# A change to a kernel

A Trainium2 kernel in Tile for eight cores. Each change is traced through the code before it is run; then its result is given, and at the end why.

## The inputs

From the reference program:

~~~python
kernel_name = 'mk_conv_preact_d2_conv_nchw64_8ecc4f'
_drawn_inputs = setup_float32
def setup_float32(seed: int = 0):
    np.random.seed(seed)
    _w = jnp.asarray
    def _rec_inputs():
        import jax
        import jax.numpy as jnp
        _gk = jax.random.key(0)
        x = -0.000125 + 0.9999 * jax.random.normal(jax.random.fold_in(_gk, 1), (8, 64, 256, 256), jnp.float32)
        return x
    x = _rec_inputs()
    def _L0_conv_setup():
        import jax, jax.numpy as jnp
        import numpy as np
        from jax import lax
        KERNEL = 3
        STRIDE = 1
        PADDING = 1
        DILATION = 1
        key = jax.random.key(0)
        k1, k2, k3, k4, k5 = jax.random.split(key, 5)
        B, C, H, W = (8, 64, 256, 256)
        x = jax.random.normal(k1, (B, C, H, W), dtype=jnp.float32)
        depthwise_weights = jax.random.normal(k2, (C, 1, KERNEL, KERNEL), dtype=jnp.float32)
        pointwise_weights = jax.random.normal(k3, (C, C, 1, 1), dtype=jnp.float32)
        attention_weights = jax.random.normal(k4, (C, C), dtype=jnp.float32)
        global_attention_weight = jax.random.normal(k5, (C, C), dtype=jnp.float32)
        return {'x': x, 'depthwise_weights': depthwise_weights, 'pointwise_weights': pointwise_weights, 'attention_weights': attention_weights, 'global_attention_weight': global_attention_weight}
    _L0_conv_all = _L0_conv_setup()
    _L0_conv_in = {k: v for k, v in _L0_conv_all.items() if k in ('depthwise_weights', 'pointwise_weights', 'attention_weights', 'global_attention_weight', )}
    del _L0_conv_all
    def _L1_conv_setup():
        import jax, jax.numpy as jnp
        import numpy as np
        from jax import lax
        B, CIN, COUT, K, H, W = (32, 64, 64, 3, 160, 160)
        STRIDE, PAD = (1, 1)
        key = jax.random.key(0)
        kx, kw = jax.random.split(key)
        x = jax.random.normal(kx, (B, CIN, H, W), dtype=jnp.float32)
        fan_in, fan_out = (CIN * K * K, COUT * K * K)
        std = float(np.sqrt(2.0 / (fan_in + fan_out)))
        w = jax.random.normal(kw, (COUT, CIN, K, K), dtype=jnp.float32) * std
        return {'x': x, 'w': w}
    _L1_conv_all = _L1_conv_setup()
    _L1_conv_in = {k: v for k, v in _L1_conv_all.items() if k in ('w', )}
    del _L1_conv_all
    return {
        "x": x,
        "L0_conv_depthwise_weights": _L0_conv_in["depthwise_weights"],
        "L0_conv_pointwise_weights": _L0_conv_in["pointwise_weights"],
        "L0_conv_attention_weights": _L0_conv_in["attention_weights"],
        "L0_conv_global_attention_weight": _L0_conv_in["global_attention_weight"],
        "L1_conv_w": _L1_conv_in["w"],
    }
def setup_float32(seed=0):
    import zlib
    import numpy as np
    out = dict(_drawn_inputs(seed))
    spreads = {}
    factors = {}
    for name, (base, spread) in spreads.items():
        noise = np.random.default_rng([zlib.crc32(name.encode()), seed]).standard_normal(out[name].shape)
        drawn = base * np.exp(spread * noise) if base else spread * noise
        out[name] = jnp.asarray(drawn.astype(out[name].dtype))
    for name, factor in factors.items():
        out[name] = (out[name] * factor).astype(out[name].dtype)
    return out
def setup_inputs():
    return {k: jnp.asarray(v).astype(jnp.bfloat16) for k, v in setup_float32(0).items()}
~~~

## The kernel

This version passes the check below.

~~~python
from contextlib import ExitStack
import numpy as np
from concourse import mybir
import concourse.bass as bass
from concourse.libnrt import PhysicalAddress, logical_to_physical_core_id
from concourse.kernels.custom_comms.operand import get_peer_info
BF = mybir.dt.bfloat16
F16 = mybir.dt.float16
F32 = mybir.dt.float32
ET = mybir.EngineType
ALU = mybir.AluOpType
ACT = mybir.ActivationFunctionType
AX = mybir.AxisListType
NPIX = 65536
U = 4
ALL8 = [list(range(8))]
def input_shard_spec():
    return {}
def _peer(arm):
    base = arm.logical - arm.logical % 8
    dst = PhysicalAddress.from_phys(logical_to_physical_core_id(base, arm.node_id_4))
    return get_peer_info(PhysicalAddress.from_phys(int(arm) % 128), dst)
def _const_table():
    t = np.zeros((128, 470), np.float32)
    p = np.arange(128)
    t[p, p] = 1.0
    t[:, 128:256] = (p[:, None] // 2 == p[None, :] // 2) * (0.5 / NPIX)
    t[:64, 342:470] = (p[:64, None] // 2 == (p[None, :] % 64) // 2) * 0.5
    sel = np.zeros((10, 11), np.float32)
    for ky in range(3):
        for kx in range(3):
            k = ky * 3 + kx
            sel[0, k] = 1
            if ky == 0:
                sel[5, k] = -1
            if ky == 2:
                sel[4, k] = -1
            if kx == 0:
                sel[3, k] = -1
            if kx == 2:
                sel[2, k] = -1
            if ky != 1 and kx != 1:
                sel[{(0, 0): 9, (0, 2): 8, (2, 0): 7, (2, 2): 6}[(ky, kx)], k] = 1
            t[:, 256 + k] = (256 - (ky != 1)) * (256 - (kx != 1)) / NPIX
    sel[0, 9] = 1
    sel[1, 10] = 1
    t[:64, 265] = 1
    t[64:, 266] = 1
    t[:80, 267:278] = np.tile(sel, (8, 1))
    t[p, 278 + p % 64] = 1
    return t
def _core_table():
    t = np.zeros((8, 128, 10), np.float32)
    for r in range(8):
        t[r, :, 0] = t[r, :, 2] = t[r, :, 3] = r == 0
        t[r, :, 1] = t[r, :, 4] = t[r, :, 5] = r == 7
        t[r, :, 6] = r != 0
        t[r, :, 7] = r != 7
        t[r, :, 8] = 1
        t[r, :, 9] = 1
        if r == 0:
            t[r, :64, 8] = 0
        if r == 7:
            t[r, 64:, 9] = 0
    return t
def kernel(tc, ins, outs):
    nc = tc.nc
    x, out = ins["x"], outs[0]
    ctab = nc.inline_tensor(_const_table(), name="ctab")
    mtab = nc.inline_tensor(_core_table(), name="mtab")
    pid = nc.sync.partition_id()
    row0 = nc.sync.snap(pid * 32)
    rtop = nc.sync.snap(((pid + 7) & 7) * 32 + 30)
    rbot = nc.sync.snap(((pid + 1) & 7) * 32)
    pid_a = nc.scalar.partition_id()
    dep = mybir.DependencyInfo(mybir.DependencyClass.Sync, mybir.DependencyReason.DATA)
    with (
        tc.sbuf_pool(name="keep", bufs=1) as kp,
        tc.sbuf_pool(name="small", bufs=2) as sp,
        tc.sbuf_pool(name="sgn", bufs=2) as gp,
        tc.sbuf_pool(name="x1p", bufs=3) as x1p,
        tc.sbuf_pool(name="op", bufs=3) as op,
        tc.psum_pool(name="ps1", bufs=2) as ps1,
        tc.psum_pool(name="ps2", bufs=2) as ps2,
        ExitStack() as stack,
        tc.manual_schedule(engines={ET.PE, ET.Activation, ET.DVE, ET.SP}),
    ):
        def small_ps(name):
            return ps1.tile([128, 2, 512], F32, name=name, tag="c1")
        X = [kp.tile([128, 36, 256], BF, name=f"x{u}") for u in range(U)]
        def load_x(u, chunks):
            xb = x[2 * u:2 * u + 2].rearrange("b c y w -> (b c) y w")
            n = 32 // chunks
            ld = []
            for c in range(chunks):
                ld.append(nc.sync.dma_start(out=X[u][:, 2 + n * c:2 + n * c + n, :], in_=xb[:, bass.ds(row0 + n * c, n), :]))
            ld.append(nc.sync.dma_start(out=X[u][:, 0:2, :], in_=xb[:, bass.ds(rtop, 2), :]))
            ld.append(nc.sync.dma_start(out=X[u][:, 34:36, :], in_=xb[:, bass.ds(rbot, 2), :]))
            return ld
        CT = kp.tile([128, 470], F32, name="CT")
        MK = kp.tile([128, 10], F32, name="MK")
        junk_v = kp.tile([128, 2048], BF, name="junk_v")
        junk_a = kp.tile([128, 2048], BF, name="junk_a")
        W1 = kp.tile([128, 9, 64], F16, name="W1")
        W2 = kp.tile([128, 9, 64], F16, name="W2")
        ID16 = kp.tile([128, 64], F16, name="ID16")
        WC32 = kp.tile([128, 64], F32, name="WC32")
        wp_cm = tc.sbuf_pool(name="setup", bufs=1)
        wp = wp_cm.__enter__()
        AG = wp.tile([64, 2, 64], BF, name="AG")
        PB = wp.tile([64, 64], BF, name="PB")
        DWB = wp.tile([128, 9], BF, name="DWB")
        WB = wp.tile([64, 576], BF, name="WB")
        warm = wp.tile([1, 1], F32, name="warm")
        nc.gpsimd.memset(warm[:], 0.0)
        nc.scalar.dma_start(out=AG[:, 0, :], in_=ins["L0_conv_attention_weights"][:, :])
        nc.scalar.dma_start(out=AG[:, 1, :], in_=ins["L0_conv_global_attention_weight"][:, :])
        nc.scalar.dma_start(out=PB[:], in_=ins["L0_conv_pointwise_weights"].rearrange("k c a b -> k (c a b)"))
        nc.scalar.activation(out=warm[:], in_=warm[:], func=ACT.Exp)
        dwv = ins["L0_conv_depthwise_weights"].rearrange("c o a b -> c (o a b)")
        nc.sync.dma_start(out=CT[:], in_=ctab[:, :])
        load_x(0, 4)
        nc.sync.dma_start(out=MK[:], in_=mtab[bass.ds(pid, 1), :, :].rearrange("o p f -> (o p) f"))
        nc.sync.dma_start(out=DWB[0:64, :], in_=dwv)
        nc.sync.dma_start(out=DWB[64:128, :], in_=dwv)
        nc.sync.dma_start(out=WB[:], in_=ins["L1_conv_w"].rearrange("o i a b -> o (i a b)"))
        ident = CT[:, 0:128]
        PM = CT[:, 128:256]
        NCNT = CT[:, 256:265]
        HM = CT[:, 265:267]
        SEL = CT[0:80, 267:278]
        IDUP = CT[:, 278:342]
        PM64 = CT[0:64, 342:470]
        P = {}
        def stats_chunk(u, c):
            if c == 0:
                P[u] = (sp.tile([128, 2, 4], F32, name="part"), sp.tile([128, 10], F32, name="ST"))
            part, ST = P[u]
            xu = X[u]
            xc = xu[:, 2 + 8 * c:10 + 8 * c, :].rearrange("p y w -> p (y w)")
            nc.vector.tensor_scalar(out=junk_v[:], in0=xc, scalar1=1.0, scalar2=0.0, op0=ALU.mult, op1=ALU.add,
                                    accum_out=part[:, 0, c:c + 1])
            nc.scalar.activation(out=junk_a[:], in_=xc, func=ACT.Square, accum_out=part[:, 1, c:c + 1])
            if c == 3:
                nc.vector.tensor_reduce(out=ST[:, 4:6], in_=xu[:, 2:34:31, :], op=ALU.add, axis=AX.X)
                nc.vector.tensor_reduce(out=ST[:, 2:4], in_=xu[:, 2:34, 0:256:255].rearrange("p y w -> p w y"), op=ALU.add, axis=AX.X)
                nc.vector.tensor_copy(out=ST[:, 6:10].rearrange("p (a b) -> p a b", a=2), in_=xu[:, 2:34:31, 0:256:255])
        def stats_close(u):
            part, ST = P[u]
            nc.vector.tensor_tensor(out=ST[:, 4:10], in0=ST[:, 4:10], in1=MK[:, 0:6], op=ALU.mult)
            nc.vector.tensor_reduce(out=ST[:, 0:2], in_=part[:], op=ALU.add, axis=AX.X)
        def stats_send(u):
            ST = P.pop(u)[1]
            pt = small_ps("pt")
            nc.tensor.matmul(pt[0:10, 0, 0:128], lhsT=ST[:], rhs=ident, start=True, stop=True)
            mine = kp.tile([10, 128], F32, name="mine", tag="mine")
            done = nc.vector.tensor_copy(out=mine[:], in_=pt[0:10, 0, 0:128])
            every = sp.tile([80, 128], F32, name="every")
            with tc.collective(replica_groups=ALL8, shared_outs=[every[:]], sems=1, alternate_barrier_sems=True) as cc:
                (recv,) = cc.sems
                inc = cc.remote_dma_broadcast_einops(every[:], mine[:], remote_sem=recv, repeat="R p f -> S (R p) f")
                cc.wait_inc(recv, inc, acquire=[every[:]])
            return every, done
        def weights1():
            SM = wp.tile([64, 2, 64], F32, name="SM")
            mx = wp.tile([64, 2], F32, name="mx")
            ssum = wp.tile([64, 2], F32, name="ssum")
            nc.vector.tensor_reduce(out=mx[:], in_=AG[:], op=ALU.max, axis=AX.X, negate=True)
            for i in range(2):
                nc.scalar.activation(out=SM[:, i, :], in_=AG[:, i, :], func=ACT.Exp, bias=mx[:, i:i + 1], accum_out=ssum[:, i:i + 1])
            PF = wp.tile([64, 64], F32, name="PF")
            nc.gpsimd.tensor_copy(out=PF[:], in_=PB[:])
            rs = wp.tile([64, 2], F32, name="rs")
            nc.vector.reciprocal(out=rs[:], in_=ssum[:])
            for i in range(2):
                nc.gpsimd.tensor_scalar(out=SM[:, i, :], in0=SM[:, i, :], scalar1=rs[:, i:i + 1], scalar2=None, op0=ALU.mult)
            pa = small_ps("pa")
            nc.tensor.matmul(pa[0:64, 0, 0:64], lhsT=PF[:], rhs=ident[0:64, 0:64], start=True, stop=True)
            nc.tensor.matmul(pa[0:64, 1, 0:64], lhsT=SM[:, 1, :], rhs=ident[0:64, 0:64], start=True, stop=True)
            yield
            PT = wp.tile([64, 64], F32, name="PT")
            GT = wp.tile([64, 64], F32, name="GT")
            nc.vector.tensor_copy(out=PT[:], in_=pa[0:64, 0, 0:64])
            nc.vector.tensor_copy(out=GT[:], in_=pa[0:64, 1, 0:64])
            pb = small_ps("pb")
            nc.tensor.matmul(pb[0:64, 0, 0:64], lhsT=PT[:], rhs=SM[:, 0, :], start=True, stop=True)
            yield
            UD = wp.tile([64, 2, 64], F32, name="UD")
            for i in range(2):
                nc.vector.tensor_copy(out=UD[:, i, :], in_=pb[0:64, 0, 0:64])
            nc.tensor.matmul(pb[:, 1, 0:64], lhsT=UD[:].rearrange("p a b -> p (a b)"), rhs=GT[:], start=True, stop=True)
            yield
            MT = wp.tile([128, 64], F32, name="MT")
            nc.vector.tensor_copy(out=MT[:], in_=pb[:, 1, 0:64])
            DW = wp.tile([128, 9], F32, name="DW")
            nc.gpsimd.tensor_copy(out=DW[:], in_=DWB[:])
            nc.gpsimd.tensor_scalar(out=WC32[:], in0=MT[:], scalar1=DW[:, 4:5], scalar2=None, op0=ALU.mult)
            for k in range(9):
                nc.gpsimd.tensor_scalar(out=W1[:, k, :], in0=MT[:], scalar1=DW[:, k:k + 1], scalar2=None, op0=ALU.mult)
            nc.gpsimd.tensor_copy(out=ID16[:], in_=IDUP)
        def weights2():
            AB = wp.tile([64, 576], F32, name="AB")
            WS = wp.tile([64, 576], F32, name="WS")
            ms = wp.tile([64, 1], F32, name="ms")
            nc.vector.tensor_scalar(out=AB[:], in0=WB[:], scalar1=-1.0, scalar2=1.0, op0=ALU.max, op1=ALU.min)
            nc.scalar.activation(out=WS[:], in_=AB[:], func=ACT.Sign)
            nc.vector.tensor_reduce(out=ms[:], in_=AB[:], op=ALU.add, axis=AX.X, apply_absolute_value=True)
            nc.vector.tensor_scalar(out=ms[:], in0=ms[:], scalar1=1.0 / 576, scalar2=None, op0=ALU.mult)
            BWD = wp.tile([64, 9, 2, 64], F16, name="BWD")
            wsv = WS[:].rearrange("p (i k) -> p k i", k=9)
            for h in range(2):
                nc.gpsimd.tensor_scalar(out=BWD[:, :, h, :], in0=wsv, scalar1=ms[:], scalar2=None, op0=ALU.mult)
            pw = small_ps("pw")
            for k in range(9):
                nc.tensor.matmul(pw[:, k // 8, (k % 8) * 64:(k % 8) * 64 + 64],
                                 lhsT=BWD[:, k].rearrange("p a b -> p (a b)"), rhs=ID16[0:64, :], start=True, stop=True)
            nc.scalar.copy(out=W2[:, 0:8, :].rearrange("p k c -> p (k c)"), in_=pw[:, 0, :])
            nc.scalar.copy(out=W2[:, 8, :], in_=pw[:, 1, 0:64])
        def prep(u, every):
            pg = small_ps("pg")
            nc.tensor.matmul(pg[:, 0, 0:11], lhsT=every[:], rhs=SEL, start=True, stop=True)
            S = sp.tile([128, 11], F32, name="S")
            nc.vector.tensor_copy(out=S[:], in_=pg[:, 0, 0:11])
            yield
            pm = small_ps("pm")
            nc.tensor.matmul(pm[:, 0, 0:2], lhsT=PM, rhs=S[:, 9:11], start=True, stop=True)
            C = sp.tile([128, 12], F32, name="C")
            m, e2, v, std, r_, nb = (C[:, i:i + 1] for i in range(6))
            rt, nbt, rb, nbb = (C[:, i:i + 1] for i in range(6, 10))
            nc.vector.tensor_copy(out=C[:, 0:2], in_=pm[:, 0, 0:2])
            nc.vector.tensor_tensor(out=v, in0=m, in1=m, op=ALU.mult)
            nc.vector.tensor_tensor(out=v, in0=e2, in1=v, op=ALU.subtract)
            nc.vector.tensor_scalar(out=v, in0=v, scalar1=0.0, scalar2=1e-5, op0=ALU.max, op1=ALU.add)
            nc.scalar.activation(out=std, in_=v, func=ACT.Sqrt)
            nc.vector.reciprocal(out=r_, in_=std)
            nc.vector.scalar_tensor_tensor(out=nb, in0=m, scalar=-1.0, in1=r_, op0=ALU.mult, op1=ALU.mult)
            nc.vector.tensor_scalar(out=C[:, 6:8], in0=C[:, 4:6], scalar1=MK[:, 6:7], scalar2=None, op0=ALU.mult)
            WCT = sp.tile([128, 64], F16, name="WCT")
            NT = sp.tile([128, 3, 2], F32, name="NT")
            K[u] = dict(WCT=WCT, NT=NT, m=m)
            def norm(a, b, s, t):
                v_ = X[u][:, a:b, :].rearrange("p y w -> p (y w)")
                nc.vector.tensor_scalar(out=v_.bitcast(F16), in0=v_, scalar1=s, scalar2=t, op0=ALU.mult, op1=ALU.add)
            norm(0, 2, rt, nbt)
            norm(2, 5, r_, nb)
            nc.vector.scalar_tensor_tensor(out=WCT[:], in0=IDUP, scalar=std, in1=WC32[:], op0=ALU.mult, op1=ALU.add)
            norm(17, 21, r_, nb)
            T = sp.tile([128, 9], F32, name="T")
            TM = sp.tile([128, 2, 9, 2], F32, name="TM")
            TH = sp.tile([128, 9, 2, 2], F16, name="TH")
            T2 = sp.tile([64, 2], F32, name="T2")
            nc.vector.tensor_scalar(out=T[:], in0=NCNT, scalar1=nb, scalar2=None, op0=ALU.mult)
            nc.vector.tensor_scalar(out=S[:, 0:9], in0=S[:, 0:9], scalar1=r_, scalar2=1.0 / NPIX, op0=ALU.mult, op1=ALU.mult)
            nc.vector.tensor_tensor(out=T[:], in0=S[:, 0:9], in1=T[:], op=ALU.add)
            for h in range(2):
                nc.vector.tensor_scalar(out=TM[:, 0, :, h], in0=T[:], scalar1=HM[:, h:h + 1], scalar2=None, op0=ALU.mult)
            nc.vector.tensor_copy(out=TH[:, :, 0, :], in_=TM[:, 0])
            nc.vector.tensor_tensor(out=TM[:, 1], in0=TM[:, 0], in1=TH[:, :, 0, :], op=ALU.subtract)
            nc.vector.tensor_copy(out=TH[:, :, 1, :], in_=TM[:, 1])
            yield
            pth = small_ps("pth")
            for k in range(9):
                nc.tensor.matmul(pth[0:64, 0, 0:4], lhsT=W1[:, k, :], rhs=TH[:, k].rearrange("p a b -> p (a b)"), start=(k == 0), stop=(k == 8))
            nc.vector.tensor_reduce(out=T2[:], in_=pth[0:64, 0, 0:4].rearrange("p (a b) -> p b a", a=2), op=ALU.add, axis=AX.X, negate=True)
            norm(5, 8, r_, nb)
            norm(21, 24, r_, nb)
            yield
            pq = small_ps("pq")
            nc.tensor.matmul(pq[:, 0, 0:2], lhsT=PM64, rhs=T2[:], start=True, stop=True)
            nc.vector.tensor_copy(out=NT[:, 0, :], in_=pq[:, 0, 0:2])
            nc.vector.tensor_scalar(out=NT[:, 1, :], in0=NT[:, 0, :], scalar1=MK[:, 8:9], scalar2=None, op0=ALU.mult)
            nc.vector.tensor_scalar(out=NT[:, 2, :], in0=NT[:, 0, :], scalar1=MK[:, 9:10], scalar2=None, op0=ALU.mult)
            nc.vector.tensor_scalar(out=C[:, 8:10], in0=C[:, 4:6], scalar1=MK[:, 7:8], scalar2=None, op0=ALU.mult)
            norm(34, 36, rb, nbb)
            norm(14, 17, r_, nb)
            norm(31, 34, r_, nb)
            yield
            norm(8, 14, r_, nb)
            norm(24, 31, r_, nb)
            yield
        TAPS = [(1, 1), (0, 1), (2, 1), (0, 0), (1, 0), (2, 0), (0, 2), (1, 2), (2, 2)]
        OC = [slice(1, 256), slice(0, 256), slice(0, 255)]
        IC = [slice(0, 255), slice(0, 256), slice(1, 256)]
        SS = {}
        X1 = {}
        K = {}
        PS = {}
        def conv1_mm(u, i):
            if i == 1:
                SS[u] = gp.tile([128, 2, 18, 256], BF, name="SS")
            p = PS[u, i] = ps1.tile([128, 2, 512], F32, name="pc1", tag="c1")
            pv = p[:].rearrange("p b (y w) -> p b y w", w=256)
            xn = X[u][:].bitcast(F16)
            for t, (ky, kx) in enumerate(TAPS):
                wt = K[u]["WCT"] if (ky, kx) == (1, 1) else W1[:, ky * 3 + kx, :]
                for rg in (0, 64):
                    for cg in (0, 64):
                        b = cg // 4 + ky
                        rows = slice(b, b + 18, 17) if i == 0 else slice(b + 2 * i - 1, b + 2 * i + 1)
                        nc.tensor.matmul(pv[cg:cg + 64, rg // 64, :, OC[kx]], lhsT=wt[rg:rg + 64, :],
                                         rhs=xn[rg:rg + 64, rows, IC[kx]], start=(t == 0), stop=(t == 8))
        def conv1_ev(u, i):
            pv = PS.pop((u, i))[:].rearrange("p b (y w) -> p b y w", w=256)
            NT = K[u]["NT"]
            for b in range(2):
                if i == 0:
                    for e, q in ((1, 0), (2, 17)):
                        nc.scalar.activation(out=SS[u][:, b, q, :], in_=pv[:, b, e - 1, :], func=ACT.Sign,
                                             scale=MK[:, 7 + e:8 + e], bias=NT[:, e, b:b + 1])
                else:
                    nc.scalar.activation(out=SS[u][:, b, 2 * i - 1:2 * i + 1, :], in_=pv[:, b], func=ACT.Sign,
                                         bias=NT[:, 0, b:b + 1])
            if i:
                X1[u, i] = x1p.tile([128, 2, 2, 256], BF, name="X1")
                nc.vector.tensor_copy(out=X1[u, i][:], in_=pv)
        def conv1(u, i):
            conv1_mm(u, i)
            conv1_ev(u, i)
        def conv2(u, j, O):
            p = ps2.tile([128, 2, 512], F32, name="pc2")
            pv = p[:].rearrange("p b (y w) -> p b y w", w=256)
            for t, (ky, kx) in enumerate(TAPS):
                for rg in (0, 64):
                    for cg in (0, 64):
                        nc.tensor.matmul(pv[cg:cg + 64, rg // 64, :, OC[kx]], lhsT=W2[rg:rg + 64, ky * 3 + kx, :],
                                         rhs=SS[u][rg:rg + 64, cg // 64, 2 * j + ky:2 * j + ky + 2, IC[kx]],
                                         start=(t == 0), stop=False)
            for rg in (0, 64):
                for cg in (0, 64):
                    nc.tensor.matmul(pv[cg:cg + 64, rg // 64], lhsT=ID16[rg:rg + 64, :],
                                     rhs=X1[u, j + 1][rg:rg + 64, cg // 64], start=False, stop=True)
            if j % 2 == 0:
                nc.scalar.activation(out=O[:], in_=pv, func=ACT.Identity, bias=K[u]["m"])
            else:
                nc.vector.tensor_scalar(out=O[:], in0=pv, scalar1=K[u]["m"], scalar2=None, op0=ALU.add)
        def ship(u, j, O):
            land = lp.tile([128, 7, 2, 2, 256], BF, name="land")
            ob = out[2 * u:2 * u + 2].rearrange("b c (g y) w -> (b c) g y w", g=16)[:, :, 2 * j:2 * j + 2, :]
            with tc.collective(replica_groups=ALL8, shared_outs=[land[:]], sems=1, stream=f"ship{j % 3}", alternate_barrier_sems=True) as cc:
                (recv,) = cc.sems
                for arm in tc.SwitchCoreId([ET.Pool, ET.SP], n=256):
                    r = arm.logical % 8
                    if r == 0:
                        nc.sync.dma_start(out=ob[:, 0:2], in_=O[:])
                        cc.wait_entry_barrier(synchronizes=[land[:]])
                        cc.wait_inc(recv, 3 * 16 + 4 * 8, acquire=[land[:]])
                        nc.sync.dma_start(out=ob[:, 2:8], in_=land[:, 0:3].rearrange("p r h y w -> p (r h) y w"))
                        nc.sync.dma_start(out=ob[:, 8:16], in_=land[:, 3:7].rearrange("p r h y w -> p (r h) y w"))
                    else:
                        p = _peer(arm)
                        cc.remote_dma(land[:, r - 1], O[:], remote_sem=recv, pid=p.peer_pid,
                                      routing_id=p.peer_routing_id, dma_engine_mask=p.peer_dma_mask)
        w1 = weights1()
        for c in range(4):
            next(w1, None)
            stats_chunk(0, c)
        stats_close(0)
        ev0, sent = stats_send(0)
        for u in range(1, U):
            for ld in load_x(u, 4):
                tc.add_manual_dep(ld.ins, sent.ins.name, dep, reason="loads behind the exchange")
        weights2()
        wp_cm.__exit__(None, None, None)
        lp = stack.enter_context(tc.sbuf_pool(name="lp", bufs=5))
        STEPS = [1, 2, 0]
        g = prep(0, ev0)
        next(g)
        next(g)
        conv1_mm(0, 1)
        next(g)
        next(g)
        conv1_ev(0, 1)
        conv1(0, 2)
        next(g)
        conv1(0, 0)
        ev = None
        for u in range(U):
            more = u + 1 < U
            def between(slot):
                nonlocal ev, g
                if not more:
                    return
                if slot < 4:
                    stats_chunk(u + 1, slot)
                    if slot == 3:
                        stats_close(u + 1)
                elif slot == 4:
                    ev, _ = stats_send(u + 1)
                elif slot == 8:
                    g = prep(u + 1, ev)
                    next(g)
                elif 8 < slot < 13:
                    next(g)
            for j in range(8):
                if j + 3 <= 8:
                    conv1(u, j + 3)
                elif more:
                    conv1(u + 1, STEPS[j - 6])
                between(2 * j)
                O = op.tile([128, 2, 2, 256], BF, name="O")
                conv2(u, j, O)
                ship(u, j, O)
                between(2 * j + 1)
            if more:
                conv1(u + 1, 0)
~~~

## The check

Each version is built for the chip and then run in the instruction-level simulator with its race detector on. The run must end, and the outputs must be finite and agree with the reference within bounds. A version can fail by a data race, a semaphore race, a deadlock, NaN or inf, wrong values, a read of memory that it has not written, or a refusal by the build. The simulator fills memory that was never written with NaN and refuses most reads of bytes that still belong to an earlier tile. Tile gives a tile its slot at its first write; tiles of one tag take their slots in the order in which the code first writes them, while other ready work may be reordered; a deadlock over slots is found when the kernel is built.

## Change 1, to the kernel above

~~~diff
--- before.py
+++ after.py
@@ -16,10 +16,13 @@
 ALL8 = [list(range(8))]
 def input_shard_spec():
     return {}
-def _peer(arm):
+def _to_rank0(arm, r):
     base = arm.logical - arm.logical % 8
-    dst = PhysicalAddress.from_phys(logical_to_physical_core_id(base, arm.node_id_4))
-    return get_peer_info(PhysicalAddress.from_phys(int(arm) % 128), dst)
+    src, dst = (PhysicalAddress.from_phys(logical_to_physical_core_id(base + i, arm.node_id_4)) for i in (r, 0))
+    return get_peer_info(src, dst)
+def _increments(arm, ranks):
+    return sum(bin(_to_rank0(arm, r).peer_dma_mask).count("1") for r in ranks)
+GROUPS = [range(1, 4), range(4, 8)]
 def _const_table():
     t = np.zeros((128, 470), np.float32)
     p = np.arange(128)
@@ -78,7 +81,7 @@
         tc.sbuf_pool(name="keep", bufs=1) as kp,
         tc.sbuf_pool(name="small", bufs=2) as sp,
         tc.sbuf_pool(name="sgn", bufs=2) as gp,
-        tc.sbuf_pool(name="x1p", bufs=3) as x1p,
+        tc.sbuf_pool(name="x1p", bufs=4) as x1p,
         tc.sbuf_pool(name="op", bufs=3) as op,
         tc.psum_pool(name="ps1", bufs=2) as ps1,
         tc.psum_pool(name="ps2", bufs=2) as ps2,
@@ -113,18 +116,20 @@
         WB = wp.tile([64, 576], BF, name="WB")
         warm = wp.tile([1, 1], F32, name="warm")
         nc.gpsimd.memset(warm[:], 0.0)
+        nc.scalar.dma_start(out=CT[:], in_=ctab[:, :])
         nc.scalar.dma_start(out=AG[:, 0, :], in_=ins["L0_conv_attention_weights"][:, :])
         nc.scalar.dma_start(out=AG[:, 1, :], in_=ins["L0_conv_global_attention_weight"][:, :])
         nc.scalar.dma_start(out=PB[:], in_=ins["L0_conv_pointwise_weights"].rearrange("k c a b -> k (c a b)"))
         nc.scalar.activation(out=warm[:], in_=warm[:], func=ACT.Exp)
         dwv = ins["L0_conv_depthwise_weights"].rearrange("c o a b -> c (o a b)")
-        nc.sync.dma_start(out=CT[:], in_=ctab[:, :])
         load_x(0, 4)
         nc.sync.dma_start(out=MK[:], in_=mtab[bass.ds(pid, 1), :, :].rearrange("o p f -> (o p) f"))
         nc.sync.dma_start(out=DWB[0:64, :], in_=dwv)
         nc.sync.dma_start(out=DWB[64:128, :], in_=dwv)
         nc.sync.dma_start(out=WB[:], in_=ins["L1_conv_w"].rearrange("o i a b -> o (i a b)"))
+        IDB = kp.tile([128, 128], BF, name="IDB")
         ident = CT[:, 0:128]
+        nc.gpsimd.tensor_copy(out=IDB[:], in_=ident)
         PM = CT[:, 128:256]
         NCNT = CT[:, 256:265]
         HM = CT[:, 265:267]
@@ -132,21 +137,50 @@
         IDUP = CT[:, 278:342]
         PM64 = CT[0:64, 342:470]
         P = {}
-        def stats_chunk(u, c):
-            if c == 0:
+        def stats_first():
+            P[0] = (sp.tile([128, 2, 4], F32, name="part"), sp.tile([128, 10], F32, name="ST"))
+            part, ST = P[0]
+            sq = sp.tile([128, 2, 4], F32, name="sq")
+            fold = ps2.tile([128, 2, 512], F32, name="pc2")
+            xu = X[0]
+            nc.gpsimd.memset(part[:], 0.0)
+            for c in range(4):
+                yield
+                xc = xu[:, 2 + 8 * c:10 + 8 * c, :].rearrange("p y w -> p (y w)")
+                for q in range(4):
+                    nc.tensor.matmul(fold[:, 0, :], lhsT=IDB[:], rhs=xc[:, 512 * q:512 * q + 512],
+                                     start=(c == 0 and q == 0), stop=(c == 3 and q == 3))
+                nc.scalar.activation(out=junk_a[:, 0:1280], in_=xc[:, 0:1280], func=ACT.Square, accum_out=sq[:, 0, c:c + 1])
+                nc.vector.scalar_tensor_tensor(out=junk_v[:, 0:768], in0=xc[:, 1280:2048], scalar=1.0, in1=xc[:, 1280:2048],
+                                               op0=ALU.mult, op1=ALU.mult, accum_out=sq[:, 1, c:c + 1])
+                if c in (0, 3):
+                    nc.vector.tensor_reduce(out=ST[:, 4 + c // 3:5 + c // 3], in_=xu[:, 2 + 31 * (c // 3), :], op=ALU.add, axis=AX.X)
+            nc.vector.tensor_reduce(out=ST[:, 2:4], in_=xu[:, 2:34, 0:256:255].rearrange("p y w -> p w y"), op=ALU.add, axis=AX.X)
+            nc.vector.tensor_copy(out=ST[:, 6:10].rearrange("p (a b) -> p a b", a=2), in_=xu[:, 2:34:31, 0:256:255])
+            nc.vector.tensor_tensor(out=ST[:, 4:10], in0=ST[:, 4:10], in1=MK[:, 0:6], op=ALU.mult)
+            nc.vector.tensor_reduce(out=ST[:, 1:2], in_=sq[:].rearrange("p a b -> p (a b)"), op=ALU.add, axis=AX.X)
+            nc.vector.tensor_reduce(out=ST[:, 0:1], in_=fold[:, 0, :], op=ALU.add, axis=AX.X)
+        def keep_warm(n):
+            w = ps2.tile([128, 2, 512], F32, name="pc2")
+            for i in range(n):
+                nc.tensor.matmul(w[:, 0, :], lhsT=IDB[:], rhs=X[0][:, 2:4, :].rearrange("p y w -> p (y w)"), start=True, stop=True)
+        def stats_sums(u, c):
+            if u not in P:
                 P[u] = (sp.tile([128, 2, 4], F32, name="part"), sp.tile([128, 10], F32, name="ST"))
+            xc = X[u][:, 2 + 8 * c:10 + 8 * c, :].rearrange("p y w -> p (y w)")
+            nc.vector.tensor_scalar(out=junk_v[:], in0=xc, scalar1=1.0, scalar2=0.0, op0=ALU.mult, op1=ALU.add,
+                                    accum_out=P[u][0][:, 0, c:c + 1])
+        def stats_squares(u, c):
+            if u not in P:
+                P[u] = (sp.tile([128, 2, 4], F32, name="part"), sp.tile([128, 10], F32, name="ST"))
+            xc = X[u][:, 2 + 8 * c:10 + 8 * c, :].rearrange("p y w -> p (y w)")
+            nc.scalar.activation(out=junk_a[:], in_=xc, func=ACT.Square, accum_out=P[u][0][:, 1, c:c + 1])
+        def stats_close(u):
             part, ST = P[u]
             xu = X[u]
-            xc = xu[:, 2 + 8 * c:10 + 8 * c, :].rearrange("p y w -> p (y w)")
-            nc.vector.tensor_scalar(out=junk_v[:], in0=xc, scalar1=1.0, scalar2=0.0, op0=ALU.mult, op1=ALU.add,
-                                    accum_out=part[:, 0, c:c + 1])
-            nc.scalar.activation(out=junk_a[:], in_=xc, func=ACT.Square, accum_out=part[:, 1, c:c + 1])
-            if c == 3:
-                nc.vector.tensor_reduce(out=ST[:, 4:6], in_=xu[:, 2:34:31, :], op=ALU.add, axis=AX.X)
-                nc.vector.tensor_reduce(out=ST[:, 2:4], in_=xu[:, 2:34, 0:256:255].rearrange("p y w -> p w y"), op=ALU.add, axis=AX.X)
-                nc.vector.tensor_copy(out=ST[:, 6:10].rearrange("p (a b) -> p a b", a=2), in_=xu[:, 2:34:31, 0:256:255])
-        def stats_close(u):
-            part, ST = P[u]
+            nc.vector.tensor_reduce(out=ST[:, 4:6], in_=xu[:, 2:34:31, :], op=ALU.add, axis=AX.X)
+            nc.vector.tensor_reduce(out=ST[:, 2:4], in_=xu[:, 2:34, 0:256:255].rearrange("p y w -> p w y"), op=ALU.add, axis=AX.X)
+            nc.vector.tensor_copy(out=ST[:, 6:10].rearrange("p (a b) -> p a b", a=2), in_=xu[:, 2:34:31, 0:256:255])
             nc.vector.tensor_tensor(out=ST[:, 4:10], in0=ST[:, 4:10], in1=MK[:, 0:6], op=ALU.mult)
             nc.vector.tensor_reduce(out=ST[:, 0:2], in_=part[:], op=ALU.add, axis=AX.X)
         def stats_send(u):
@@ -210,6 +244,7 @@
             wsv = WS[:].rearrange("p (i k) -> p k i", k=9)
             for h in range(2):
                 nc.gpsimd.tensor_scalar(out=BWD[:, :, h, :], in0=wsv, scalar1=ms[:], scalar2=None, op0=ALU.mult)
+            yield
             pw = small_ps("pw")
             for k in range(9):
                 nc.tensor.matmul(pw[:, k // 8, (k % 8) * 64:(k % 8) * 64 + 64],
@@ -241,42 +276,50 @@
             def norm(a, b, s, t):
                 v_ = X[u][:, a:b, :].rearrange("p y w -> p (y w)")
                 nc.vector.tensor_scalar(out=v_.bitcast(F16), in0=v_, scalar1=s, scalar2=t, op0=ALU.mult, op1=ALU.add)
-            norm(0, 2, rt, nbt)
-            norm(2, 5, r_, nb)
-            nc.vector.scalar_tensor_tensor(out=WCT[:], in0=IDUP, scalar=std, in1=WC32[:], op0=ALU.mult, op1=ALU.add)
-            norm(17, 21, r_, nb)
             T = sp.tile([128, 9], F32, name="T")
             TM = sp.tile([128, 2, 9, 2], F32, name="TM")
             TH = sp.tile([128, 9, 2, 2], F16, name="TH")
             T2 = sp.tile([64, 2], F32, name="T2")
-            nc.vector.tensor_scalar(out=T[:], in0=NCNT, scalar1=nb, scalar2=None, op0=ALU.mult)
-            nc.vector.tensor_scalar(out=S[:, 0:9], in0=S[:, 0:9], scalar1=r_, scalar2=1.0 / NPIX, op0=ALU.mult, op1=ALU.mult)
-            nc.vector.tensor_tensor(out=T[:], in0=S[:, 0:9], in1=T[:], op=ALU.add)
-            for h in range(2):
-                nc.vector.tensor_scalar(out=TM[:, 0, :, h], in0=T[:], scalar1=HM[:, h:h + 1], scalar2=None, op0=ALU.mult)
-            nc.vector.tensor_copy(out=TH[:, :, 0, :], in_=TM[:, 0])
-            nc.vector.tensor_tensor(out=TM[:, 1], in0=TM[:, 0], in1=TH[:, :, 0, :], op=ALU.subtract)
-            nc.vector.tensor_copy(out=TH[:, :, 1, :], in_=TM[:, 1])
+            def window_sums():
+                nc.vector.tensor_scalar(out=T[:], in0=NCNT, scalar1=nb, scalar2=None, op0=ALU.mult)
+                nc.vector.tensor_scalar(out=S[:, 0:9], in0=S[:, 0:9], scalar1=r_, scalar2=1.0 / NPIX, op0=ALU.mult, op1=ALU.mult)
+                nc.vector.tensor_tensor(out=T[:], in0=S[:, 0:9], in1=T[:], op=ALU.add)
+                for h in range(2):
+                    nc.vector.tensor_scalar(out=TM[:, 0, :, h], in0=T[:], scalar1=HM[:, h:h + 1], scalar2=None, op0=ALU.mult)
+                nc.vector.tensor_copy(out=TH[:, :, 0, :], in_=TM[:, 0])
+                nc.vector.tensor_tensor(out=TM[:, 1], in0=TM[:, 0], in1=TH[:, :, 0, :], op=ALU.subtract)
+                nc.vector.tensor_copy(out=TH[:, :, 1, :], in_=TM[:, 1])
+            if u:
+                window_sums()
+                yield
+            nc.vector.scalar_tensor_tensor(out=WCT[:], in0=IDUP, scalar=std, in1=WC32[:], op0=ALU.mult, op1=ALU.add)
+            norm(0, 2, rt, nbt)
+            norm(2, 5, r_, nb)
+            norm(17, 21, r_, nb)
+            if not u:
+                window_sums()
+            yield
+            norm(5, 9, r_, nb)
+            norm(21, 25, r_, nb)
             yield
             pth = small_ps("pth")
             for k in range(9):
                 nc.tensor.matmul(pth[0:64, 0, 0:4], lhsT=W1[:, k, :], rhs=TH[:, k].rearrange("p a b -> p (a b)"), start=(k == 0), stop=(k == 8))
             nc.vector.tensor_reduce(out=T2[:], in_=pth[0:64, 0, 0:4].rearrange("p (a b) -> p b a", a=2), op=ALU.add, axis=AX.X, negate=True)
-            norm(5, 8, r_, nb)
-            norm(21, 24, r_, nb)
             yield
             pq = small_ps("pq")
             nc.tensor.matmul(pq[:, 0, 0:2], lhsT=PM64, rhs=T2[:], start=True, stop=True)
             nc.vector.tensor_copy(out=NT[:, 0, :], in_=pq[:, 0, 0:2])
             nc.vector.tensor_scalar(out=NT[:, 1, :], in0=NT[:, 0, :], scalar1=MK[:, 8:9], scalar2=None, op0=ALU.mult)
             nc.vector.tensor_scalar(out=NT[:, 2, :], in0=NT[:, 0, :], scalar1=MK[:, 9:10], scalar2=None, op0=ALU.mult)
+            yield
             nc.vector.tensor_scalar(out=C[:, 8:10], in0=C[:, 4:6], scalar1=MK[:, 7:8], scalar2=None, op0=ALU.mult)
             norm(34, 36, rb, nbb)
             norm(14, 17, r_, nb)
             norm(31, 34, r_, nb)
             yield
-            norm(8, 14, r_, nb)
-            norm(24, 31, r_, nb)
+            norm(9, 14, r_, nb)
+            norm(25, 31, r_, nb)
             yield
         TAPS = [(1, 1), (0, 1), (2, 1), (0, 0), (1, 0), (2, 0), (0, 2), (1, 2), (2, 2)]
         OC = [slice(1, 256), slice(0, 256), slice(0, 255)]
@@ -285,7 +328,7 @@
         X1 = {}
         K = {}
         PS = {}
-        def conv1_mm(u, i):
+        def conv1_mm(u, i, after={}):
             if i == 1:
                 SS[u] = gp.tile([128, 2, 18, 256], BF, name="SS")
             p = PS[u, i] = ps1.tile([128, 2, 512], F32, name="pc1", tag="c1")
@@ -299,6 +342,8 @@
                         rows = slice(b, b + 18, 17) if i == 0 else slice(b + 2 * i - 1, b + 2 * i + 1)
                         nc.tensor.matmul(pv[cg:cg + 64, rg // 64, :, OC[kx]], lhsT=wt[rg:rg + 64, :],
                                          rhs=xn[rg:rg + 64, rows, IC[kx]], start=(t == 0), stop=(t == 8))
+                if t in after:
+                    next(after[t])
         def conv1_ev(u, i):
             pv = PS.pop((u, i))[:].rearrange("p b (y w) -> p b y w", w=256)
             NT = K[u]["NT"]
@@ -329,77 +374,94 @@
                 for cg in (0, 64):
                     nc.tensor.matmul(pv[cg:cg + 64, rg // 64], lhsT=ID16[rg:rg + 64, :],
                                      rhs=X1[u, j + 1][rg:rg + 64, cg // 64], start=False, stop=True)
-            if j % 2 == 0:
-                nc.scalar.activation(out=O[:], in_=pv, func=ACT.Identity, bias=K[u]["m"])
+            m = K[u]["m"]
+            if u == 0 and j == 1:
+                nc.scalar.activation(out=O[:, 0], in_=pv[:, 0], func=ACT.Identity, bias=m)
+                nc.vector.tensor_scalar(out=O[:, 1], in0=pv[:, 1], scalar1=m, scalar2=None, op0=ALU.add)
+            elif j % 2 == 0:
+                nc.scalar.activation(out=O[:], in_=pv, func=ACT.Identity, bias=m)
             else:
-                nc.vector.tensor_scalar(out=O[:], in0=pv, scalar1=K[u]["m"], scalar2=None, op0=ALU.add)
+                nc.vector.tensor_scalar(out=O[:], in0=pv, scalar1=m, scalar2=None, op0=ALU.add)
         def ship(u, j, O):
             land = lp.tile([128, 7, 2, 2, 256], BF, name="land")
             ob = out[2 * u:2 * u + 2].rearrange("b c (g y) w -> (b c) g y w", g=16)[:, :, 2 * j:2 * j + 2, :]
-            with tc.collective(replica_groups=ALL8, shared_outs=[land[:]], sems=1, stream=f"ship{j % 3}", alternate_barrier_sems=True) as cc:
-                (recv,) = cc.sems
+            with tc.collective(replica_groups=ALL8, shared_outs=[land[:]], sems=2, stream=f"ship{j % 3}", alternate_barrier_sems=True) as cc:
                 for arm in tc.SwitchCoreId([ET.Pool, ET.SP], n=256):
                     r = arm.logical % 8
                     if r == 0:
                         nc.sync.dma_start(out=ob[:, 0:2], in_=O[:])
                         cc.wait_entry_barrier(synchronizes=[land[:]])
-                        cc.wait_inc(recv, 3 * 16 + 4 * 8, acquire=[land[:]])
-                        nc.sync.dma_start(out=ob[:, 2:8], in_=land[:, 0:3].rearrange("p r h y w -> p (r h) y w"))
-                        nc.sync.dma_start(out=ob[:, 8:16], in_=land[:, 3:7].rearrange("p r h y w -> p (r h) y w"))
+                        for sem, g in zip(cc.sems, GROUPS):
+                            a, b = g[0], g[-1] + 1
+                            cc.wait_inc(sem, _increments(arm, g), acquire=[land[:, a - 1:b - 1]])
+                            nc.sync.dma_start(out=ob[:, 2 * a:2 * b], in_=land[:, a - 1:b - 1].rearrange("p r h y w -> p (r h) y w"))
                     else:
-                        p = _peer(arm)
-                        cc.remote_dma(land[:, r - 1], O[:], remote_sem=recv, pid=p.peer_pid,
+                        p = _to_rank0(arm, r)
+                        cc.remote_dma(land[:, r - 1], O[:], remote_sem=cc.sems[r > 3], pid=p.peer_pid,
                                       routing_id=p.peer_routing_id, dma_engine_mask=p.peer_dma_mask)
         w1 = weights1()
+        s0 = stats_first()
+        next(s0)
         for c in range(4):
             next(w1, None)
-            stats_chunk(0, c)
-        stats_close(0)
-        ev0, sent = stats_send(0)
+            next(s0, None)
+        nc.scalar.activation(out=warm[:], in_=warm[:], func=ACT.Sqrt)
+        w2 = weights2()
+        ev, sent = stats_send(0)
         for u in range(1, U):
             for ld in load_x(u, 4):
                 tc.add_manual_dep(ld.ins, sent.ins.name, dep, reason="loads behind the exchange")
-        weights2()
+        next(w2)
+        keep_warm(8)
+        g = prep(0, ev)
+        next(g)
+        next(g)
+        keep_warm(8)
+        for c in range(4):
+            stats_squares(1, c)
+        next(g)
+        conv1_mm(0, 1, after={5: g})
+        next(g)
+        conv1_ev(0, 1)
+        next(g)
+        conv1_mm(0, 2)
+        next(w2, None)
+        conv1_ev(0, 2)
+        next(g)
+        conv1(0, 3)
         wp_cm.__exit__(None, None, None)
         lp = stack.enter_context(tc.sbuf_pool(name="lp", bufs=5))
-        STEPS = [1, 2, 0]
-        g = prep(0, ev0)
-        next(g)
-        next(g)
-        conv1_mm(0, 1)
-        next(g)
-        next(g)
-        conv1_ev(0, 1)
-        conv1(0, 2)
-        next(g)
-        conv1(0, 0)
-        ev = None
+        D = [1, 0, 2, 3, 4, 5, 6, 7]
         for u in range(U):
-            more = u + 1 < U
+            more, more2 = u + 1 < U, u + 2 < U
             def between(slot):
                 nonlocal ev, g
-                if not more:
-                    return
-                if slot < 4:
-                    stats_chunk(u + 1, slot)
-                    if slot == 3:
-                        stats_close(u + 1)
-                elif slot == 4:
+                if u == 0 and 1 <= slot <= 4:
+                    stats_sums(1, slot - 1)
+                    if slot == 4:
+                        stats_close(1)
+                if more and slot == (5 if u == 0 else 2):
                     ev, _ = stats_send(u + 1)
-                elif slot == 8:
+                if more and slot == 8:
                     g = prep(u + 1, ev)
-                    next(g)
-                elif 8 < slot < 13:
-                    next(g)
-            for j in range(8):
-                if j + 3 <= 8:
-                    conv1(u, j + 3)
-                elif more:
-                    conv1(u + 1, STEPS[j - 6])
-                between(2 * j)
+                if more and 8 <= slot < 16:
+                    next(g, None)
+                if more2 and slot in (3, 5, 7, 14):
+                    c = (3, 5, 7, 14).index(slot)
+                    stats_squares(u + 2, c)
+                    stats_sums(u + 2, c)
+                    if c == 3:
+                        stats_close(u + 2)
+            C1 = [[3, 0], [4], [5], [6], [7], [8]]
+            if u == 0:
+                C1[0:2] = [[], [0, 4]]
+            for p in range(8):
+                for i in C1[p] if p < 6 else ():
+                    conv1(u, i)
+                if p >= 6 and more:
+                    conv1(u + 1, p - 5)
+                between(2 * p)
                 O = op.tile([128, 2, 2, 256], BF, name="O")
-                conv2(u, j, O)
-                ship(u, j, O)
-                between(2 * j + 1)
-            if more:
-                conv1(u + 1, 0)
+                conv2(u, D[p], O)
+                ship(u, D[p], O)
+                between(2 * p + 1)
~~~

### Trace

1. Hunks in order.
   - `_to_rank0`, `_increments`, `GROUPS`: peer info and wait counts toward rank 0.
   - `x1p` goes to bufs=4.
   - The CT load moves to the scalar queue, and a new `IDB` bf16 [128,128] sits in `keep`.
   - `stats_first` replaces the u=0 statistics, with a `fold` tile on tag pc2, `sq` and `part`.
   - `keep_warm` uses pc2. `stats_sums`, `stats_squares` and `stats_close` are split.
   - `weights2` becomes a generator.
   - `prep` is reordered, with more yields and new norm row ranges.
   - `conv1_mm` takes `after`. `conv2` splits its evacuation at u=0, j=1.
   - `ship` uses two semaphores.
   - The main driver gets new slots, the order `D` and the lists `C1`.

2. Ship counts. The old wait was 3*16 + 4*8 = 80. The new one sums mask popcounts for ranks 1..3 and 4..7. Senders choose `cc.sems[r > 3]`, so r=1..3 increment sem 0 and r=4..7 increment sem 1, matching the `zip`. The acquired slices are land[0:3] and land[3:7], and the out rows are 2:8 and 8:16, as before. Each wait asks for its group's complete sum, so no partial arrival satisfies it. The barrier internals of `tc.collective` are not printed.

3. SBUF total, in bytes with 32-byte padding.
   - keep: 73728 + 1888 + 64 + 8192 + 1152 + 1152 + 128 + 256 + 512 + 256 = 87328.
   - small: 1280*2 = 2560. sgn: 36864. x1p: 8192. op: 6144. lp: 5*14336 = 71680.
   - The sum is 212768, against 208 KiB = 212992, which the Trainium skill's SBUF page gives as the approximate usable size. By that figure it fits with 224 bytes over. Any fixed reserve of the builder is not shown.

4. `stats_first`. The driver calls `next(s0)` once, then four times. The first call stops at the c=0 yield; the next four run the bodies c=0..3 and the tail. `fold` is one group of 16 matmuls, started at c=0, q=0 and stopped at c=3, q=3, in bank 0 of a pc2 tile. ST columns: 4 at c=0, 5 at c=3, then 2:4, 6:10, 1 and 0, so all ten are written before `stats_send`. `sq` gets all eight entries. Does `accum_out` of `scalar_tensor_tensor` add when op1 is mult? The builder's definition is not printed, so that stays unresolved.

5. `keep_warm`, second call. It reads X[0] rows 2:4 as bf16 after `norm(2, 5)` put fp16 bits there. A bf16 exponent of all ones would need an fp16 exponent of 31, which normalised data does not have. The values are finite, and `w` is never read.

6. `prep` for u=0.
   - Call 1: pg. Call 2: pm, WCT, norms 0-5 and 17-21, window sums. Call 3: norms 5-9 and 21-25.
   - `conv1_mm(0, 1, after={5: g})` reads rows 1..4 and 17..20, which are normalised. After t=5, call 4 does pth in the other c1 slot.
   - Call 5 does pq and writes NT; only then does `conv1_ev(0, 1)` read NT.
   - Call 6 and `conv1_mm(0, 2)` need rows 3..6 and 19..22, which are ready. `next(w2, None)` builds W2 in the free c1 slot. Call 7 finishes the norms.
   For u=0 the order holds.

7. X1 and SS at u=0. X1 1,2,3 exist before the loop. p=0 runs conv2 j=1, reading SS rows 2..5 (i=1,2,3). p=1 writes i=0 and i=4, then j=0 reads rows 0..3. p=2 writes i=5, after X1 1 and 2 were consumed. At p=6 X1 7, 8 and (u+1,1) are alive, three of four slots. The last, j=7, reads rows 14..17, and row 17 came from i=0. No stall arises.

8. Statistics slots. For u=0, the sums of unit 1 run at slots 1..4, the close at 4, the send at 5. P[2] starts at slot 3 and closes at 14, then is sent at u=1 slot 2. P[3] follows the same pattern one unit later. Every close precedes its send, and the raw X[u+2] is read before its own norms at slot 8 of the next unit.

9. `prep` for u+1 >= 1. Here `if u:` adds `window_sums()` and a yield. One `next(g, None)` runs per slot 8..15:
   - slot 8: pg, S.
   - slot 9: pm, C, `K[u] = dict(WCT=WCT, NT=NT, m=m)`, window sums.
   - slot 10: WCT, norms 0-5 and 17-21.
   - slot 11: norms 5-9 and 21-25.
   - slot 12: pth, T2.
   - slot 13: pq, then `nc.vector.tensor_copy(out=NT[:, 0, :], in_=pq[:, 0, 0:2])`.
   - slots 14 and 15: the remaining norms.

10. Is NT written before conv1 of the next unit evacuates? In the loop, `if p >= 6 and more: conv1(u + 1, p - 5)` comes before `between(2 * p)`. At u=0, p=6, the slots run so far are 0..11, ending with p=5's `between(11)`. So `conv1(1, 1)` is written after four calls of g. Its matmuls find WCT and rows 1..4 and 17..20 ready. `conv1_ev(1, 1)` then fetches `NT = K[u]["NT"]`, which exists as a name from slot 9, and issues Sign with `bias=NT[:, 0, b:b + 1]`. The only writers of that NT tile are at slot 13, after `conv2(0, 6)` and `ship`.

11. Could anything order the read behind that write? Dependencies follow code order, so the later copy becomes a writer behind the reader, not its producer. A tile takes its slot at its first write, and this NT has none yet. NT of unit 0 is a different tile of the tag. In the old driver, slots 8..11 reached pq, so NT was written before j=6; the two extra yields pushed it to slot 13. At p=7 NT is written, so only i=1 of units 1, 2 and 3 is hit.

12. Weighing. The read of unit 1's NT at p=6 of u=0 happens on every schedule, since no write precedes it. It is expected to surface as a read of a tile never written. The tight SBUF sum and the accumulator form are only possibilities. The forecast is G.

Verdict before the run: it reads memory that it has not written, or goes out of bounds (chance of passing: 3 in 100).

### Result

The version read memory that it had not written, or went out of bounds.

~~~text
concourse.bass_interp.WorkerFailure: Worker process crashed during simulation: 1 (exit code 1), 2 (exit code 1), 3 (exit code 1), 4 (exit code 1), 5 (exit code 1), 6 (exit code 1), 7 (exit code 1), 8 (exit code 1)
Worker 1 raised RuntimeError: Attempt to read data for sbuf tensor NT_3065 (id: 78) accessed memory that's uninitialized
(The other workers' errors are in this exception's `raised`, and on stderr.)
~~~

## Trying a fix

Step 10 found this fault: `NT_3065` is unit 1's NT, read as the bias in `conv1_ev(1, 1)` before its first write at slot 13. Six calls of g must precede slot 12; starting `prep` at slot 6 supplies them for units 1, 2 and 3.

~~~diff
--- before.py
+++ after.py
@@ -443,7 +443,7 @@
                 if more and slot == (5 if u == 0 else 2):
                     ev, _ = stats_send(u + 1)
-                if more and slot == 8:
+                if more and slot == 6:
                     g = prep(u + 1, ev)
-                if more and 8 <= slot < 16:
+                if more and 6 <= slot < 16:
                     next(g, None)
                 if more2 and slot in (3, 5, 7, 14):
~~~

Slots 6 to 11 make six calls, so NT is written before p=6, and slots 12 and 13 finish the norms. The statistics of the next unit are sent at slot 5 or 2, and its sums are closed by then, so no raw row is lost. Slot counts and space stay. What the first fault may have hidden is the two-semaphore ship, where streams 1 meet across units through `D`, and the accumulator form; a pass is more likely than not. Chance of passing: 77 in 100.

The patched version passed the check.

The run confirms that starting `prep` at slot 6 cures the fault, a read ahead of its write, though the patched version was not run on a chip. Nothing of the change is undone. What is given up is the room between the exchange and its first reader: unit 1's exchange, sent at slot 5, has its result read at slot 6 instead of slot 8. The two changed lines passed together, neither tested alone.

## Why change 1 failed

The deciding rule is Tile's: dependencies follow the order in which the code writes the accesses, so a later write cannot feed an earlier read. Before the change the driver reached pq at slot 11, ahead of j=6, and that protected the same read.

A chip (not run) would use whatever bytes the slot held as Sign's bias, so signs could come out wrong.

The trace in hindsight. Step 10 decided it, with step 9's slot table; recounting gives the same four calls before p=6 and slot 13 for NT. Two side remarks are false.

Step 8: "before its own norms at slot 8 of the next unit". In the failing version slot 8 only begins `prep`; the first norm, `norm(0, 2, rt, nbt)`, is call 3, slot 10, as step 9 itself lists. The ordering it concluded still holds, and it also holds in the patched version, where call 3 comes at slot 8.

Step 6: "Call 6 and `conv1_mm(0, 2)` need rows 3..6 and 19..22". Only `conv1_mm(0, 2)` reads those rows; call 6 normalises rows 34-36, 14-17 and 31-34. The rows are ready since call 3, so the conclusion stands.

Step 3's sum recounts to 212768. That this run reached simulation settles the space doubt. Step 4's accumulator doubt rested on an unprinted definition; the patched version keeps that line and agrees with the reference. Step 2 left the barrier internals unseen, and the patched version keeps the two-semaphore ship unchanged.

To carry over. When yields are added to a generator that a driver advances one step per slot, recount the slot at which each tile is written and compare it with the first consumer's place in the loop, for the first unit and the later ones separately.
